# A change to a kernel

A Trainium2 kernel in raw Bass. Each change is traced through the code before it is run; then its result is given, and at the end why.

## The inputs

From the reference program:

~~~python
kernel_name = 'mk_gnn_preln_d4_gnn_r16_ca5f5a'
~~~

The reference program's inputs, by name, type and shape:

~~~text
x: float32 [6250, 128]
src: int32 [206250]
dst: int32 [206250]
edge_attr_10: float32 [206250, 10]
edge_weight: float32 [206250]
L0_gnn_weight: float32 [128, 128]
L0_gnn_bias: float32 [128]
L0_gnn_gamma: float32 [128]
L0_gnn_beta: float32 [128]
L1_gnn_Wq: float32 [128, 128]
L1_gnn_bq: float32 [128]
L1_gnn_Wk: float32 [128, 128]
L1_gnn_bk: float32 [128]
L1_gnn_Wv: float32 [128, 128]
L1_gnn_bv: float32 [128]
L1_gnn_We: float32 [128, 10]
L1_gnn_Wskip: float32 [128, 128]
L1_gnn_bskip: float32 [128]
L1_gnn_gamma: float32 [128]
L1_gnn_beta: float32 [128]
L2_gnn_W: float32 [128, 128]
L2_gnn_b: float32 [128]
L3_gnn_W: float32 [128, 128]
L3_gnn_W_self: float32 [128, 128]
~~~

## The kernel

This version passes the check below. Parts that the changes do not touch are left out, as marked.

~~~python
from contextlib import ExitStack
import concourse.bass as bass
from concourse import mybir
f32, bf16, i32, i16 = mybir.dt.float32, mybir.dt.bfloat16, mybir.dt.int32, mybir.dt.int16
ALU = mybir.AluOpType
ACT = mybir.ActivationFunctionType
AX = mybir.AxisListType
ENG = mybir.EngineType
P = 128
CH = 16
GR = 4
AR = 8
TABLES = 8
MASKED = 1.0e30
NOTHING = 1.0e29
LN_EPS = BN_EPS = 1e-5
def gnn_kernel(nc, x, src, dst, ea, ew, w0, b0, g0, be0, wq, bq, wk, bk, wv, bv, we, wskip, bskip,
               g1, be1, w2, b2, w3, wself, out):
    N, F = x.shape
    E = src.shape[0]
    ED = ea.shape[1]
    assert F == P
    W = (N + P - 1) // P
    NP = W * P
    T = (E + P - 1) // P
    assert T % GR == 0
    GN = T // GR + W - 1
    PB = (GN * GR + P - 1) // P
    PC = PB * P
    GQ = PC // GR
    NCH = PC // CH
    assert NCH % 2 == 0
    X1 = 1 + ED
    FX = F + X1
    XP = 3 * X1
    XX = 3 * XP
    SCALE = float(F) ** -0.5
    FAR = 1 << 13
    assert FAR >= NP + P
    FULL = N // P
    REST = N - FULL * P
    BLK = [(b, min(4, W - b)) for b in range(0, W, 4)]
    NB = len(BLK)
    QB = [(b, min(3, W - b)) for b in range(0, W, 3)]
    NQ = len(QB)
    assert N % 2 == 0
    FW = N // 2
    FP = T + FW - 1
    NBK = (FP + 63) // 64
    FB = NBK // 2
    assert FB * P == FP and FP == NBK * 64
    FA = (FW + P - 1) // P
    J = 2 * W
    HB = 16
    NPL = NBK // 4
    NPRE = NBK - NPL
    PRE_CH = NPRE * 4
    PRE_N = PRE_CH * 4
    PRE_T = NPRE * NB
    HALVES = (NB + 1) // 2
    AK = W + 2
    def dram(name, shape, dt):
        return nc.dram_tensor(name, shape, dt).ap()
    W1 = W + 1
    ROWS = P * W1
    def by_partition(t):
        return t.rearrange("(p w) f -> p w f", p=P)
# ... lines 68 to 81 left out
    bw_d = dram("weighted_blocks", [NPRE, P, W * P], f32)
    sums_d = dram("attention_sums", [(W + AR) * P, FX], f32)
    agg_d = [dram(f"node_sums{l}", [AK * P, F], f32) for l in range(2)]
    ctx = ExitStack()
    with ctx:
        def sb(name, shape, dt=f32):
            return ctx.enter_context(nc.sbuf_tensor(name, shape, dt))
        def sem(name):
            return ctx.enter_context(nc.semaphore(name))
        X = sb("X", [P, W, F])
        NH = max(W * F, CH * FX + CH * P + GR * P + AR * FX)
        NR1 = max((3 * W * FX + 1) // 2, 5 * CH * P, 4 * PC, FB * 2 * P, (3 * W * P + 1) // 2, 2 * TABLES * 4 * P)
        hflat = sb("H", [P, NH])[:, :]
        H = hflat[:, 0:W * F].rearrange("p (w f) -> p w f", f=F)
        HT = sb("HT", [P, max(NP, 2 * P * ED + PC, 2 * PC, 3 * CH * P)])[:, :]
        accflat = sb("ACC", [P, max(W * FX, 2 * PC + FW + 1, 4 * PC, 3 * FP // 2)])[:, :]
        ACC = accflat[:, 0:W * FX].rearrange("p (w f) -> p w f", f=FX)
        r1 = sb("R1", [P, NR1])[:, :]
        R2 = sb("R2", [P, 2 * CH * P], f32)
        G = sb("G", [P, CH, FX])
# ... lines 102 to 127 left out
        WT = sb("WT", [P, 3, P])
        C = sb("C", [P, FX])
        VX = sb("VX", [P, X1])
        VXT = sb("VXT", [X1, P])
        xbias = sb("xbias", [X1, 1])
        r2b = R2[:, :].bitcast(bf16)
        def pairs(ap):
            return ap.rearrange("p (b e) -> p b e", e=P)
# ... lines 136 to 140 left out
        at = 2 * P * ED
# ... lines 142 to 144 left out
        ea_parts = ea_flat.rearrange("p (a j e) -> p j a e", j=3, a=X1)
        assert at + XP * P // 2 <= NH
        rows_srcf = pairs(HT[:, 2 * P * ED:2 * P * ED + PC])
        prep = sb("prep", [P, 4 * PB + 3 * (W - 1)])
# ... lines 149 to 162 left out
        at = P + 5
# ... lines 164 to 174 left out
        at = 0
# ... lines 176 to 182 left out
        at = (at + FA * FB + 1) // 2
# ... lines 184 to 194 left out
        w_first = R2[:, at:at + NBK]
        assert at + NBK <= 2 * CH * P
        fine_rows = r1[:, 0:FB * 2 * P].rearrange("p (b k e) -> p b k e", k=2, e=P)
        fine_dst, fine_src = fine_rows[:, :, 0, :], fine_rows[:, :, 1, :]
# ... lines 199 to 207 left out
        hot_v = r2b[:, 2 * P * HB:2 * P * HB + 2 * J * HB].rearrange("p (u g j q) -> p u g j q", u=2, g=HB // 2, j=J)
        assert 2 * (P + J) * HB <= 4 * CH * P
        ramp = G[:, :, :].rearrange("p j f -> p (j f)").bitcast(bf16)[:, 0:2 * P].rearrange("p (j q) -> p j q", q=2)
        adj = htb[:, 0:2 * W * P].rearrange("p (u w c) -> p u w c", u=2, w=W)
# ... lines 212 to 216 left out
        QT = accflat[:, 0:NP]
        QK = QT.rearrange("p (w n) -> p w n", n=P)
        QX3 = r1b[0:X1, 0:3 * NP].rearrange("p (i m) -> p i m", i=3)
        q_rem = l2[0:X1, 0:2 * 4 * P].rearrange("p (u m) -> p u m", u=2)
        at = 0
        GT = r1[:, at:at + 2 * GR * P].rearrange("p (u j e) -> p u j e", u=2, j=GR)
        at += 2 * GR * P
        GX = r1[0:XX, at:at + AR * GR * P // 2].bitcast(bf16).rearrange("p (u m) -> p u m", u=AR)
        at += AR * GR * P // 2
        masked = r1[:, at:at + 3 * GR * P].rearrange("p (k m) -> p k m", k=3)
        BEHIND = at + 3 * GR * P
        assert BEHIND <= NR1
        penalty = r2b[:, 2 * CH * P:4 * CH * P].rearrange("p (u j e) -> p u j e", u=2, j=CH)
        G_att = [G[:, :, :], hflat[:, 0:CH * FX].rearrange("p (j f) -> p j f", f=FX)]
        at = CH * FX
        locrow = hflat[:, at:at + CH * P].bitcast(bf16).rearrange("p (u m) -> p u m", u=2)
        at += CH * P
        ET = hflat[:, at:at + GR * P].rearrange("p (j n) -> p j n", n=P)
        at += GR * P
        sums = hflat[:, at:at + AR * FX].rearrange("p (j f) -> p j f", f=FX)
        assert at + AR * FX <= NH
        queries = R2[:, 0:AR * P].rearrange("p (j n) -> p j n", n=P)
        extras = [l2[0:XX, j * P // 2:(j + 1) * P // 2].bitcast(bf16) for j in range(AR)]
        winrow = R2[:, 0:PC // 2].bitcast(i16)
        EXT = r1[0:X1, 0:NP]
        FG = (FB + 3) // 4
        ew_rows = l2[:, 0:2 * 4 * P].rearrange("p (u j e) -> p u j e", u=2, j=4)
        w_parts = cols_pc[:, PC:PC + 3 * 2 * P].bitcast(bf16).rearrange("p (k m) -> p k m", k=3)
        at = FP + (NBK * W + 1) // 2
        w_rem = accflat[:, at:at + 4 * P]
        assert at + 4 * P <= accflat.shape[1] and PC + 6 * P <= cols_pc.shape[1]
        BW_load = [o[:, 0:NP] for o in (accflat, r1)]
        BW_here = hflat[:, 0:NP]
        at = NP
        by_node = r1[:, at:at + 3 * 4 * P].rearrange("p (u m) -> p u m", u=3)
        assert at + 3 * 4 * P <= NR1 and FP // 2 + J * HB // 2 <= cols_pc.shape[1] and 5 * J * HB <= 4 * CH * P
        hot_s2 = G[:, :, :].rearrange("p j f -> p (j f)")[:, 0:P * HB].bitcast(bf16).rearrange("p (u g j q) -> p u g j q", u=2, g=HB // 2, j=P)
        ramp2 = G[:, :, :].rearrange("p j f -> p (j f)")[:, P * HB:P * HB + P].bitcast(bf16).rearrange("p (j q) -> p j q", q=2)
        pieces = [r2b[:, k * J * HB:(k + 1) * J * HB] for k in range(5)] + [cols_pc.bitcast(bf16)[:, FP:FP + J * HB]]
        hot_w = [[o.rearrange("p (g j q) -> p g j q", g=HB // 2, j=J) for o in pieces[3 * u:3 * u + 3]] for u in range(2)]
        hot_v2 = l2[:, 0:J * HB // 2].bitcast(bf16).rearrange("p (g j q) -> p g j q", g=HB // 2, j=J)
        h_node = l2[:, J * HB // 2:J * HB // 2 + 2 * P].rearrange("p (u f) -> p u f", u=2)
        blocks = [X[:, :, :].rearrange("p w f -> p (w f)"), HT[:, 0:NP]]
        columns2 = cols_pc[:, 0:320].bitcast(bf16).rearrange("p (u k q) -> p u k q", u=2, k=5)
        at = 0
        pieces_a = []
        for _ in range(7):
            pieces_a.append(accflat[:, at:at + J * HB // 2].bitcast(bf16).rearrange("p (g j q) -> p g j q", g=HB // 2, j=J))
            at += J * HB // 2
        hot_wa, hot_va = [pieces_a[0:3], pieces_a[3:6]], pieces_a[6]
        ramp_a = accflat[:, at:at + P].bitcast(bf16).rearrange("p (j q) -> p j q", q=2)
        at += P
        columns_a = accflat[:, at:at + 320].bitcast(bf16).rearrange("p (u k q) -> p u k q", u=2, k=5)
        at += 320
        staged = [accflat[:, at:at + 8 * P]]
        assert at + 8 * P <= accflat.shape[1]
        at = BEHIND
        hot_sa = r1[:, at:at + P * HB].bitcast(bf16).rearrange("p (u g j q) -> p u g j q", u=2, g=HB // 2, j=P)
        at += P * HB
        staged += [r1[:, at + k * 8 * P:at + (k + 1) * 8 * P] for k in range(3)]
        assert at + 3 * 8 * P <= NR1 and 4 * J * HB == NP == W * F
        H3T = r1[:, 0:NP]
        AGT = hflat[:, 0:NP]
        unordered = sb("unordered", [P, 1], i32)
        psum = ctx.enter_context(nc.psum_tensor("psum", [P, 8, 512], f32))
        def bank4(b):
            return psum[:, b, :].rearrange("p (k f) -> p k f", f=P)
        def dep(s):
            return psum[:, s // 3, (s % 3) * FX:(s % 3 + 1) * FX]
        s_w = sem("weights_loaded")
        s_wt = sem("weights_transposed")
        s_wtc = sem("transposed_weights_copied")
        s_x = sem("x_loaded")
        s_iota = sem("iota_written")
        s_const = sem("constants_written")
        s_padd = sem("dst_table_filled")
        s_pad = sem("src_and_weight_tables_filled")
        s_pade = sem("attribute_table_filled")
        s_linb = sem("linear_src_and_weights_loaded")
        s_lin = sem("linear_edges_loaded")
        s_cmp = sem("orders_edges_boundaries_counted")
        s_cmps = sem("orders_starts_boundaries_summed")
        s_place = sem("places_known")
        s_vp = sem("counting_step")
        s_vp2 = sem("placing_step")
        s_fd = sem("fine_prep_operands_written")
        s_hs = sem("fine_prep_products")
        s_frow = sem("fine_rows_gathered")
        s_fval = sem("fine_rows_are_numbers")
        s_ft = sem("fine_rows_transposed")
        s_ftv = sem("fine_values_copied")
        s_fts = sem("fine_sources_copied")
        s_hinit = sem("first_node_sums_stored")
        s_hsplit = sem("rows_split")
        s_hhi = sem("high_parts_written")
        s_o1 = sem("pair_one_hots_written")
        s_bm = sem("adjacency_built")
        s_ev = sem("adjacency_copied")
        s_ast = [sem("adjacency_stored0"), sem("adjacency_stored1")]
        s_al = [sem(f"weighted_block_then_adjacency_loaded{k}") for k in range(3)]
        s_ag = sem("block_aggregated")
        s_zr = sem("block_parts_added")
# ... lines 319 to 381 left out
        s_nmo = sem("old_maximum_ready")
        s_min = sem("new_maximum_ready")
        s_exp = sem("exponentials_ready")
        s_c = sem("correction_ready")
# ... lines 386 to 390 left out
        s_hv = sem("value_one_hots_written")
        s_wo = sem("weighted_one_hots_written")
# ... lines 393 to 403 left out
        TAIL = T * P - E
        assert 0 < TAIL and 0 < REST
        def fills(t, fill, m, end):
            for r0, r1_, c0 in [(T - 1, T, (P - TAIL) * m)] + [(r, min(r + P, end), 0) for r in range(T, end, P)]:
                for c in range(c0, P * m, P):
                    n = min(P, P * m - c)
                    yield t[r0:r1_, c:c + n], fill[0:r1_ - r0, 0:n]
# ... lines 411 to 413 left out
        WEIGHTS = 16 * (7 + 1 + 9 + 3)
        DST_PADS, PADS, ATTR_PADS = 16 * (1 + len(dst_fills)), 16 * (2 + len(src_ew_fills)), 16 * (1 + len(attr_fills))
        def load_windows(eng, first, n):
            return nc.values_load_multi_w_load_instructions(
                win[0:1, bass.ds(first, n)], engines=[eng], min_val=0, max_val=W - 1,
                skip_runtime_bounds_check_because="a count of at most W - 1 boundaries")[1]
        def load_flag(eng):
            return nc.values_load_multi_w_load_instructions(
                unordered[0:1, 0:1], engines=[eng], min_val=0, max_val=P,
                skip_runtime_bounds_check_because="a count of partitions")[1][0]
        assert PC % CH == 0 and GN >= 2 * AR
        def slot(p):
            return G_att[p // CH % 2][:, p % CH, :]
        def load_places(first, n):
            return nc.values_load_multi_w_load_instructions(
                put[0:1, bass.ds(first, n)], engines=[ENG.SP], min_val=0, max_val=W + AR - 1,
                skip_runtime_bounds_check_because="a window's number, or one of the places after them")[1]
        COLS_READY = 16 * (2 + FG)
        def block_of(i):
            return i // 3 * 4 + i % 3 if i < NPRE else 4 * (i - NPRE) + 3
        def step_of_turn(i, g):
            return 8 * i + 11 + 8 * g // NB
        def turns_in(k):
            i0 = max(0, (k - 18) // 8)
            return [(i, g) for i in range(i0, min(NPRE, i0 + 3)) for g in range(NB) if step_of_turn(i, g) == k]
        STEPS = max(GN + 5, step_of_turn(NPRE - 1, NB - 1) + 1)
# ... lines 440 to 445 left out
        number_of = {what: c for c, what in enumerate(made)}
        assert len(made) == len(number_of) == PRE_N + PRE_T
        def bank_beside(what):
            return (1, 2, 7)[number_of[what] % 3]
        def place_of(t):
            return NB * (4 * (t // NB) + 3) + t % NB
        def builds_after(n):
            m, place_ = n // (4 * NB), n % (4 * NB)
            if m >= NPL:
                return []
            return [PRE_N + 16 * m + u for u in range(16) if 3 * NB * u // 16 + 1 == place_]
        def one_hots_before(n):
            return [(PRE_CH + 4 * m + j, k) for m in range(NPL) for j in range(4) for k in range(5)
                    if 4 * NB * m + 3 * NB * 4 * j // 16 + 1 - 10 + 2 * k == n]
        @block.sync
        def _(sp):
# ... lines 462 to 530 left out
            def load_rows(c):
                if c >= 2:
                    sp.wait_ge(s_mem, c - 1)
                rows = loc_p[c * CH:(c + 1) * CH, :].rearrange("(a j) e -> a (j e)", a=1)
                sp.dma_start(locrow[:, c % 2, :], rows.broadcast_to([P, CH * P])).then_inc(s_lr[c % 2], 16)
            def load_attrs(m):
                if m >= 4:
                    sp.wait_ge(s_use, 2 * m - 6)
                h = m % 2 * CH // 2
                sp.dma_start(G_att[m // 2 % 2][:, h:h + CH // 2, F + 1:FX],
                             ea_p[m * CH // 2:(m + 1) * CH // 2, :].rearrange("j (e a) -> e j a", a=ED)).then_inc(s_ea[m % 4], 16)
            def load_queries(k):
                if k >= AR:
                    sp.wait_ge(s_row, k - AR + 1)
                number = numbers[k % GR]
                sp.dma_start(queries[:, k % AR, :], q_d[:, bass.ds(number, 1), :].rearrange("p a c -> p (a c)")).then_inc(s_qw[k % AR], 16)
                extra = x_d.rearrange("i a (w n) -> (i a) w n", n=P)[:, bass.ds(number, 1), :].broadcast_to([XP, 3, P])
                sp.dma_start(extras[k % AR], extra).then_inc(s_qw[k % AR], 16)
                parts = ea_x[k].rearrange("r j e -> r (j e)").unsqueeze(0).broadcast_to([3, XP, GR * P])
                sp.dma_start(GX[:, k % AR, :], parts).then_inc(s_qw[k % AR], 16)
            def put_sums(k):
                sp.wait_ge(s_acc, k + 1)
                sp.dma_start(sums_d.rearrange("(w n) f -> n w f", n=P)[:, bass.ds(places[k % GR], 1), :].rearrange("n a f -> n (a f)"),
                             sums[:, k % AR, :]).then_inc(s_fl[k % AR], 16)
# ... lines 555 to 567 left out
            def load_columns(i):
                o = columns_a if i < NPRE else columns2
                if i not in (0, 1, NPRE, NPRE + 1):
                    sp.wait_ge(s_wo, 4 * i - 4)
                b = block_of(i)
                sp.dma_start(o[:, i % 2], cols_d[:, :, 64 * b:64 * b + 64]).then_inc(s_pc[i % 2], 16)
            def store_turned(i, h):
                first, end = 8 * P * h, min(NP, 8 * P * (h + 1))
                c = HALVES * i + h
                sp.wait_ge(s_te, NB * i + min(NB, 2 * h + 2))
                sp.dma_start(bw_d[i][:, first:end], staged[c % 4][:, 0:end - first]).then_inc(s_bst[c % 4], 16)
# ... lines 579 to 581 left out
            AHEAD = 8
# ... lines 583 to 615 left out
            def load_block(i):
                if i >= 2:
                    sp.wait_ge(s_tm, NB * (block_of(i - 2) + 1))
                sp.dma_start(BW_load[i % 2], bw_d[i]).then_inc(s_al[i % 2], 16)
# ... lines 620 to 689 left out
            def gather_attrs(k):
                if k == 0:
                    pool.wait_ge(s_pade, ATTR_PADS)
                    pool.wait_ge(s_hsplit, 1)
                if k >= 2:
                    pool.wait_ge(s_eaw[k % 2], 16 * (k // 2))
                    pool.wait_ge(s_arl, 2 * k - 3)
                tile = bass.IndirectOffsetOnAxis(ap=toff[:, k:k + 1], axis=0)
                pool.indirect_dma_start(out=rows_ea[:, k % 2, :], out_offset=None, in_=ea_t, in_offset=tile).then_inc(s_eag[k % 2], 16)
            def gather_weights(r):
                g = r // 4
                if g >= 2:
                    pool.wait_ge(s_ft, 2 * FG + g - 1)
                tile = bass.IndirectOffsetOnAxis(ap=toff_f[:, r:r + 1], axis=0)
                pool.indirect_dma_start(out=ew_rows[:, g % 2, r % 4, :], out_offset=None, in_=ew_t, in_offset=tile).then_inc(s_hx[g % 2], 16)
            def add_nodes(l):
                for b in range(NBK):
                    first = pool.value_load(node0[0:1, b:b + 1], min_val=0, max_val=2 * FW - 2)
                    pool.wait_ge(s_me, l * NBK + b + 1)
                    if l * NBK + b > 0:
                        pool.wait_ge(s_pd, 16 * (l * NBK + b))
                    pool.dma_start(agg_d[l][bass.ds(first, P), :], node_s[:, b % 2, :], accum_op=ALU.add).then_inc(s_pd, 16)
                    if l == 0 and b % 4 == 3 and b // 4 < PB:
                        gather_attrs(b // 4)
                    if l == 0 and b < FB:
                        gather_weights(b)
# ... lines 716 to 734 left out
        def _(v):
            steps = [0]
            def step(ins):
                steps[0] += 1
                ins.then_inc(s_d, 1)
                v.wait_ge(s_d, steps[0])
            def tt(o, a, b, op):
                return v.tensor_tensor(o, a, b, op)
            def ts(o, a, s1, s2, op0, op1=ALU.bypass):
                return v.tensor_scalar(o, a, s1, s2, op0, op1)
            def reduce(o, a, op=ALU.add):
                return v.tensor_reduce(out=o, in_=a, op=op, axis=AX.X)
# ... lines 747 to 784 left out
            def placing(done, base, k, m):
                n = [0]
                def do(ins):
                    n[0] += 1
                    ins.then_inc(done, 1)
                    v.wait_ge(done, base + k * m + n[0])
                return do
            with v.If(load_flag(ENG.DVE) > 0):
                do = placing(s_vp, 0, 0, 0)
                do(ts(next_l, dst_l, 1, None, ALU.logical_shift_right))
                do(v.tensor_copy(hi, next_l))
                do(ts(hi, hi, float(FW), None, ALU.min))
# ... lines 797 to 840 left out
            ends = tile_dst.bitcast(i32)[:, :, P - 1]
            step(ts(ta_i.bitcast(i32), ends, P.bit_length(), None, ALU.logical_shift_right))
            step(ts(tb_i.bitcast(i32), ends, 1, None, ALU.logical_shift_right))
            step(ts(tb_i.bitcast(i32), tb_i.bitcast(i32), P - 1, None, ALU.bitwise_and))
            step(v.tensor_copy(ta, ta_i.bitcast(i32)))
# ... lines 846 to 861 left out
            step(ts(bb_i.bitcast(i32), ba_i.bitcast(i32), P - 1, None, ALU.bitwise_and))
            step(ts(ba_i.bitcast(i32), ba_i.bitcast(i32), P.bit_length() - 1, None, ALU.logical_shift_right))
            step(v.tensor_copy(ba, ba_i.bitcast(i32)))
            step(v.tensor_copy(bb, bb_i.bitcast(i32)))
            step(tt(bnd_c, ba.unsqueeze(2).broadcast_to([P, FA, FB]), iota[:, 0:FB].unsqueeze(1).broadcast_to([P, FA, FB]), ALU.is_equal))
            step(tt(bnd_r, bb.unsqueeze(2).broadcast_to([P, FA, P]), iota[:, :].unsqueeze(1).broadcast_to([P, FA, P]), ALU.is_equal))
            v.sem_inc(s_fd, 1)
            step(ts(halfc_i, iota_i[:, :], 1, None, ALU.logical_shift_right))
            step(v.tensor_copy(halfc, halfc_i))
            step(ts(part_i, iota_p[:, :], 1, None, ALU.bitwise_and))
# ... lines 872 to 902 left out
            PG = (PB + 3) // 4
            v.wait_ge(s_rows, 16 * PB)
            window, local = rows_src.bitcast(i32), rows_dst.bitcast(i32)
            step(ts(local, window, P - 1, None, ALU.bitwise_and))
            step(ts(window, window, P.bit_length() - 1, None, ALU.logical_shift_right))
            step(v.scalar_tensor_tensor(rows_srcf, local, float(W1), window, ALU.mult, ALU.add))
            v.sem_inc(s_srcf, 1)
# ... lines 910 to 914 left out
            v.wait_ge(s_ptd, PG)
            step(ts(fine_sw.bitcast(i32), fine_src.bitcast(i32), P.bit_length() - 1, None, ALU.logical_shift_right))
            step(ts(fine_src.bitcast(i32), fine_src.bitcast(i32), P - 1, None, ALU.bitwise_and))
            step(v.scalar_tensor_tensor(fine_dst, fine_dst.bitcast(i32), float(W), fine_sw.bitcast(i32), ALU.mult, ALU.add))
# ... lines 919 to 921 left out
            step(ts(nl_i.bitcast(i32), node, 1.0, None, ALU.mult))
            step(ts(nw_i.bitcast(i32), nl_i.bitcast(i32), P.bit_length() - 1, None, ALU.logical_shift_right))
            step(ts(nl_i.bitcast(i32), nl_i.bitcast(i32), P - 1, None, ALU.bitwise_and))
            step(v.tensor_copy(nl, nl_i.bitcast(i32)))
# ... lines 926 to 954 left out
            def pair_one_hots(q):
                u, at = q % 2, slice(q * HB, (q + 1) * HB)
                if q >= 2:
                    v.wait_ge(s_bm, 2 * q - 2)
                twos = "p (g q) -> p g q"
                tt(hot_s[:, u], sl_c[:, at].rearrange(twos, q=2).unsqueeze(2).broadcast_to([P, HB // 2, P, 2]),
                   ramp.unsqueeze(1).broadcast_to([P, HB // 2, P, 2]), ALU.is_equal)
                tt(hot_v[:, u], val_c[:, at].rearrange(twos, q=2).unsqueeze(2).broadcast_to([P, HB // 2, J, 2]),
                   ramp[:, 0:J, :].unsqueeze(1).broadcast_to([P, HB // 2, J, 2]), ALU.is_equal).then_inc(s_o1, 1)
            def add_parts(l, b):
                n = l * NBK + b
                v.wait_ge(s_ag, n + 1)
                if n >= 2:
                    v.wait_ge(s_mg, n - 1)
                ts(merge_s[:, b % 2, :], iota[:, :], mcol[:, b:b + 1], None, ALU.is_equal)
                reduce(sum_s[:, b % 2, :], psum[:, 4 + b % 2, 0:3 * F].rearrange("p (k f) -> p f k", k=3)).then_inc(s_zr, 1)
# ... lines 971 to 980 left out
            def attr_rest(k):
                v.wait_ge(s_ahm, 2 * k + 1)
                tt(ea_rem, rows_ea[:, k % 2, :].rearrange("p (e a) -> p a e", a=ED), ea_parts[:, 0, 1:X1, :], ALU.subtract).then_inc(s_arl, 1)
            def attr_low(k):
                v.wait_ge(s_ahm, 2 * k + 2)
                tt(ea_parts[:, 2, 1:X1, :], ea_rem, ea_parts[:, 1, 1:X1, :], ALU.subtract).then_inc(s_arl, 1)
            def weight_parts(g):
                n = min(4, FB - 4 * g) * P
                v.wait_ge(s_fts, FG + g + 1)
                tt(w_rem[:, 0:n], psum[:, 7, 0:n], w_parts[:, 0, 0:n], ALU.subtract).then_inc(s_ftv, 1)
                v.wait_ge(s_ftv, FG + 2 * g + 1)
                step(v.tensor_copy(w_parts[:, 1, 0:n], w_rem[:, 0:n]))
                tt(w_parts[:, 2, 0:n], w_rem[:, 0:n], w_parts[:, 1, 0:n], ALU.subtract).then_inc(s_ftv, 1)
# ... lines 994 to 1011 left out
            def batch_norm(l, use, gamma, beta):
# ... lines 1013 to 1027 left out
                for b, (w0_, n) in enumerate(BLK):
                    v.wait_ge(s_bt, l * NB + b + 1)
                    full = n if w0_ + n < W else n - 1
                    if full:
                        o = X[:, w0_:w0_ + full, :]
# ... lines 1033 to 1053 left out
            step(v.tensor_copy(win[:, :], of_group[0:1, :]))
            step(ts(l2[0:1, 0:P].bitcast(i32), iota_i[0:1, :], AR - 1, None, ALU.bitwise_and))
            step(ts(l2[0:1, P:2 * P], l2[0:1, 0:P].bitcast(i32), float(W), None, ALU.add))
            for first in range(0, GQ, P):
                n = min(P, GQ - first)
                step(tt(turn_of[:, first:first + n], l2[0:1, P:P + n], of_group[0:1, first:first + n], ALU.subtract))
            step(tt(turn_of[:, 0:GQ - 1], turn_of[:, 0:GQ - 1], same_w[0:1, 1:GQ], ALU.mult))
            step(v.memset(turn_of[:, GN - 1:GQ], 0.0))
            step(tt(put[:, :], turn_of, of_group[0:1, :], ALU.add))
            for b, (w0_, n) in enumerate(BLK):
                at = slice(w0_ * P, (w0_ + n) * P)
                rest = q_rem[:, b % 2, 0:n * P]
                v.wait_ge(s_qh, 2 * b + 1)
                v.scalar_tensor_tensor(rest, psum[0:X1, 6 + b % 2, 0:n * P], xbias[:, 0:1], QX3[:, 0, at],
                                       ALU.add, ALU.subtract).then_inc(s_qx, 1)
                v.wait_ge(s_qx, 2 * b + 1)
                step(v.tensor_copy(QX3[:, 1, at], rest))
                tt(QX3[:, 2, at], rest, QX3[:, 1, at], ALU.subtract).then_inc(s_qx, 1)
            v.wait_ge(s_tab, 32)
            v.wait_ge(s_trc, 2 * NB)
            step(v.memset(sums, 0.0))
            for u in range(2):
                step(v.memset(G_att[u][:, :, F:F + 1], 1.0))
            v.sem_inc(s_att, 1)
            oldm, newm, dif, corr = (att[:, k, :] for k in range(4))
            def mask_rows(c):
                v.wait_ge(s_lr[c % 2], 16 * (c // 2 + 1))
                ts(penalty[:, c % 2], pairs(locrow[:, c % 2, :]), row[:, 0:1], MASKED, ALU.not_equal, ALU.mult).then_inc(s_mem, 1)
            def hot_step(q, k):
                i = q // 4
                beside = q < PRE_CH
                u, at = q % 2, slice(q % 4 * HB, (q % 4 + 1) * HB)
                columns = (columns_a if beside else columns2)[:, i % 2, :, at]
                hs = (hot_sa if beside else hot_s2)[:, u]
                hv = hot_va if beside else hot_v2
                hw = (hot_wa if beside else hot_w)[u]
                rp = ramp_a if beside else ramp2
                twos = "p (g q) -> p g q"
                if k == 0:
                    if q % 4 == 0:
                        v.wait_ge(s_pc[i % 2], 16 * (i // 2 + 1))
                    if q >= 2:
                        v.wait_ge(s_wb, 4 * q - 4)
                    tt(hs, columns[:, 1].rearrange(twos, q=2).unsqueeze(2).broadcast_to([P, HB // 2, P, 2]),
                       rp.unsqueeze(1).broadcast_to([P, HB // 2, P, 2]), ALU.is_equal)
                elif k == 1:
                    if q >= 1:
                        v.wait_ge(s_wo, q)
                    tt(hv, columns[:, 0].rearrange(twos, q=2).unsqueeze(2).broadcast_to([P, HB // 2, J, 2]),
                       rp[:, 0:J, :].unsqueeze(1).broadcast_to([P, HB // 2, J, 2]), ALU.is_equal).then_inc(s_hv, 1)
                else:
                    if k == 2:
                        v.wait_ge(s_hv, q + 1)
                    ins = tt(hw[k - 2], hv, columns[:, k].rearrange(twos, q=2).unsqueeze(2).broadcast_to([P, HB // 2, J, 2]), ALU.mult)
                    if k == 4:
                        ins.then_inc(s_wo, 1)
            v.wait_ge(s_qd, 32 * NB)
            step(v.tensor_copy(ramp_a, iota[:, :].unsqueeze(2).broadcast_to([P, P, 2])))
            mask_rows(0)
            for k in range(GN + 5):
                p, q = k - 1, k - 4
                if p in range(GN):
                    if p:
                        v.wait_ge(s_min, p)
                    tt(oldm[:, p % CH:p % CH + 1], newm[:, (p - 1) % CH:(p - 1) % CH + 1], anew[:, p:p + 1], ALU.max).then_inc(s_nmo, 1)
                if q in range(GN):
                    v.wait_ge(s_use, q + 1)
                    v.wait_ge(s_c, q + 1)
                    if q:
                        v.wait_ge(s_acc, q)
                    if q >= AR:
                        v.wait_ge(s_fl[q % AR], 16 * (q // AR))
                    v.scalar_tensor_tensor(sums[:, q % AR, :], sums[:, (q - 1) % AR, :], corr[:, q % CH:q % CH + 1],
                                           psum[:, 6, 0:FX], ALU.mult, ALU.add).then_inc(s_acc, 1)
                if p in range(GN):
                    v.wait_ge(s_row, p + 1)
                    if p >= 3:
                        v.wait_ge(s_et, p - 2)
                    if p * GR % CH == 0:
                        v.wait_ge(s_mem, p * GR // CH + 1)
                    v.wait_ge(s_nmo, p + 1)
                    at = p * GR % CH
                    v.tensor_tensor_reduce(out=masked[:, p % 3, :], in0=psum[:, 3 + p % 2, :],
                                           in1=penalty[:, p * GR // CH % 2, at:at + GR, :].rearrange("p j e -> p (j e)"),
                                           scale=1.0, scalar=oldm[:, p % CH:p % CH + 1],
                                           op0=ALU.add, op1=ALU.min, accum_out=newm[:, p % CH:p % CH + 1]).then_inc(s_min, 1)
                    if k % 4 == 2 and (k // 4 + 1) * CH < GN * GR:
                        mask_rows(k // 4 + 1)
                    v.wait_ge(s_min, p + 1)
                    ts(dif[:, p % CH:p % CH + 1], newm[:, p % CH:p % CH + 1], oldm[:, p % CH:p % CH + 1], stay[:, p:p + 1],
                       ALU.subtract, ALU.min).then_inc(s_dif, 1)
                if k < 2 * PRE_CH:
                    for j in range(2) if k % 2 == 0 else range(2, 5):
                        hot_step(k // 2, j)
            v.wait_ge(s_acc, GN)
            den = lns[:, 0, :]
            for b, (w0_, n) in enumerate(BLK):
                c = next(c for c in range(4) if b < NB * (c + 1) // 4)
                if b == NB * c // 4:
                    at = slice(w0_, min(W, 4 * (NB * (c + 1) // 4)))
                    v.wait_ge(s_ea[c], 16 * len(range(c, (GN + 1) // 2, 4)) + 16)
                    step(ts(den[:, at], ACC[:, at, F], 1.0e-37, None, ALU.max))
                    step(v.reciprocal(den[:, at], den[:, at]))
                o = ACC[:, w0_:w0_ + n, :]
                tt(o, o, den[:, w0_:w0_ + n].unsqueeze(2).broadcast_to([P, n, FX]), ALU.mult).then_inc(s_agn, 1)
            v.wait_ge(s_agn, NB)
            batch_norm(1, 1, cols[:, 5:6], cols[:, 6:7])
            layer_norm(2)
            v.sem_inc(s_h, 1)
            step(v.tensor_copy(ramp2, iota[:, :].unsqueeze(2).broadcast_to([P, P, 2])))
            def add_sources(n):
                w0_, k = BLK[n % NB]
                o = HT[:, w0_ * P:(w0_ + k) * P]
                v.wait_ge(s_tm, n + 1)
                if n < NB:
                    v.tensor_copy(o, psum[:, 5 + n % 3, 0:k * P]).then_inc(s_ta, 1)
                else:
                    v.wait_ge(s_ta, n - NB + 1)
                    tt(o, o, psum[:, 5 + n % 3, 0:k * P], ALU.add).then_inc(s_ta, 1)
# ... lines 1173 to 1177 left out
            def add_blocks(use):
                for b, (w0_, n) in enumerate(BLK):
                    v.wait_ge(s_mo, use * NB + b + 1)
                    o = X[:, w0_:w0_ + n, :]
                    tt(o, o, bank4(2 + b % 2)[:, 0:n, :], ALU.add).then_inc(s_moc, 1)
                v.wait_ge(s_moc, (use + 1) * NB)
# ... lines 1184 to 1197 left out
        def _(t):
            def mm(o, lhs_t, rhs, start=True, stop=True):
                return nc.tensor.matmul(o, lhs_t, rhs, start=start, stop=stop)
            t.wait_ge(s_w, WEIGHTS)
            t.wait_ge(s_const, 1)
            for k, m in enumerate((2, 3, 4)):
                nc.tensor.transpose(bank4(6)[:, k, :], Wm[:, m, :], ident[:, :])
            mm(psum[:, 4, 0:FX], Wm[:, 1, :], C[:, :])
            mm(psum[:, 4, FX:FX + 1], C[:, 0:F], cols[:, 3:4])
            mm(psum[0:X1, 4, FX + 1:FX + 2], C[:, F:FX], cols[:, 3:4])
            nc.tensor.transpose(psum[0:X1, 5, 0:P], VX[:, :], ident[:, :]).then_inc(s_wt, 1)
            t.wait_ge(s_cmp, 1)
# ... lines 1210 to 1238 left out
            PG = (PB + 3) // 4
            t.wait_ge(s_loc, 1)
            def to_columns(a, rows):
                for g in range(PG):
                    n = min(4, PB - 4 * g)
                    for j in range(n):
                        last_ins = nc.tensor.transpose(bank4(g)[:, j, :], rows[:, 4 * g + j, :], ident[:, :])
                    last_ins.then_inc(s_pt, 1)
            assert PG <= 4
            t.wait_ge(s_srcf, 1)
            to_columns(0, rows_srcf)
# ... lines 1250 to 1268 left out
            def build(b, u):
                n = 8 * b + u
                if u % 2 == 0:
                    t.wait_ge(s_o1, n // 2 + 1)
                if n >= 2:
                    t.wait_ge(s_ev, n - 1)
                for k in range(8):
                    q = 8 * (u % 2) + k
                    last_ins = mm(psum[:, 2 * (u % 2) + k // 4, k % 4 * P:k % 4 * P + J],
                                  hot_s[:, n // 2 % 2, q // 2, :, q % 2], hot_v[:, n // 2 % 2, q // 2, :, q % 2])
                last_ins.then_inc(s_bm, 1)
            def aggregate(l, b, block, windows):
                for w in windows:
                    last_ins = mm(psum[:, 4 + b % 2, 0:3 * F], block[:, w, :], H3[:, w, :, :].rearrange("p k f -> p (k f)"),
                                  start=w == 0, stop=w == W - 1)
                if w == W - 1:
                    last_ins.then_inc(s_ag, 1)
            def merge(l, b):
                n = l * NBK + b
                t.wait_ge(s_zr, n + 1)
                if l == 0 and n >= 1:
                    t.wait_ge(s_me, n)
                if l == 1:
                    t.wait_ge(s_me, n - 1)
                mm(psum[:, 6 + b % 2 * l, 0:F], merge_s[:, b % 2, :], sum_s[:, b % 2, :]).then_inc(s_mg, 1)
            def transposes(use, view, given=None, rows=P):
                t.wait_ge(s_trc, use * NB)
                for b, (w0_, n) in enumerate(BLK):
                    if given is not None:
                        t.wait_ge(given, b + 1)
                    if b >= 2:
                        t.wait_ge(s_trc, use * NB + b - 1)
                    for j in range(n):
                        last_ins = nc.tensor.transpose(bank4(b % 2)[0:rows, j, :], view(w0_ + j), ident[:, :])
                    last_ins.then_inc(s_tr, 1)
            def products(use, emit):
                t.wait_ge(s_moc, use * NB)
                for b, (w0_, n) in enumerate(BLK):
                    if b >= 2:
                        t.wait_ge(s_moc, use * NB + b - 1)
                    emit(2 + b % 2, w0_, n).then_inc(s_mo, 1)
            def transposes_back(l):
                t.wait_ge(s_bn, l + 1)
                for b, (w0_, n) in enumerate(BLK):
                    if b >= 2:
                        t.wait_ge(s_btc, l * NB + b - 1)
                    for j in range(n):
                        w = w0_ + j
                        m = min(P, N - w * P)
                        last_ins = nc.tensor.transpose(bank4(4 + b % 2)[0:m, j, :], HT[:, w * P:w * P + m], ident[:, :])
                    last_ins.then_inc(s_bt, 1)
            def turn_weights(g):
                n = min(4, FB - 4 * g)
                t.wait_ge(s_hx[g % 2], 16 * sum(min(4, FB - 4 * h) for h in range(g % 2, g + 1, 2)))
                if g >= 1:
                    t.wait_ge(s_ftv, FG + 2 * g - 1)
                for j in range(n):
                    last_ins = nc.tensor.transpose(bank4(7)[:, j, :], ew_rows[:, g % 2, j, :], ident[:, :])
                last_ins.then_inc(s_ft, 1)
# ... lines 1328 to 1351 left out
            for b, (w0_, n) in enumerate(BLK):
# ... lines 1353 to 1355 left out
                mm(psum[:, 4 + b % 2, 0:n * P], C[:, 0:F], HT[:, w0_ * P:(w0_ + n) * P])
                mm(psum[0:X1, 6 + b % 2, 0:n * P], C[:, F:FX], HT[:, w0_ * P:(w0_ + n) * P]).then_inc(s_q, 1)
            t.wait_ge(s_qx, 2 * NB)
            t.wait_ge(s_qh, 2 * NB)
            t.wait_ge(s_att, 1)
            def wait_for_bank(c):
                if c >= 3:
                    kind, before = made[c - 3]
                    t.wait_ge(s_we if kind == "build" else s_te, before + 1)
            def build_weighted(n):
                beside = n < PRE_N
                q, i = n // 4, n % 4
                hs, hw = (hot_sa, hot_wa) if beside else (hot_s2, hot_w)
                bank = bank_beside(("build", n)) if beside else n % 3
                if i == 0:
                    t.wait_ge(s_wo, q + 1)
                if beside:
                    wait_for_bank(number_of["build", n])
                else:
                    t.wait_ge(s_we, max(PRE_N, n - 2))
                for k in range(4):
                    r = 4 * i + k
                    for part in range(3):
                        last_ins = mm(psum[:, bank, k * P:k * P + J], hs[:, q % 2, r // 2, :, r % 2],
                                      hw[q % 2][part][:, r // 2, :, r % 2], start=part == 0, stop=part == 2)
                last_ins.then_inc(s_wb, 1)
            def turn_beside(i, g):
                w0_, n = BLK[g]
                if g == 0:
                    t.wait_ge(s_we, 16 * i + 16)
                wait_for_bank(number_of["turn", NB * i + g])
                o = blocks[i % 2].rearrange("p (c w) -> p c w", w=W)
                bank = bank_beside(("turn", NB * i + g))
                for j in range(n):
                    last_ins = nc.tensor.transpose(bank4(bank)[:, j, :], o[:, :, w0_ + j], ident[:, :])
                last_ins.then_inc(s_tt, 1)
            for k in range(STEPS):
                turns = turns_in(k)
                if k - 4 in range(GN):
                    t.wait_ge(s_etc, k - 3)
                    if k % 2 == 0:
                        t.wait_ge(s_ea[(k - 4) // 2 % 4], 16 * ((k - 4) // 8 + 1))
                    if k >= 5:
                        t.wait_ge(s_acc, k - 4)
                    for j in range(GR):
                        last_ins = mm(psum[:, 6, 0:FX], ET[:, j, :], slot(GR * (k - 4) + j), start=j == 0, stop=j == GR - 1)
                    last_ins.then_inc(s_use, 1)
                if k - 3 in range(GN):
                    t.wait_ge(s_exp, k - 2)
                    if k >= 4:
                        t.wait_ge(s_etc, k - 3)
                    for j in range(GR):
                        last_ins = nc.tensor.transpose(bank4(5)[:, j, :], masked[:, (k - 3) % 3, j * P:(j + 1) * P], ident[:, :])
                    last_ins.then_inc(s_et, 1)
                if 2 * k - 5 in range(PRE_N):
                    build_weighted(2 * k - 5)
                if k - 1 in range(GN):
                    t.wait_ge(s_gt, k)
                    if k >= 3:
                        t.wait_ge(s_min, k - 2)
                    t.wait_ge(s_qw[(k - 1) % AR], 48 * ((k - 1) // AR + 1))
                    o = psum[:, 3 + (k - 1) % 2, :]
                    mm(o, extras[(k - 1) % AR], GX[:, (k - 1) % AR, :], stop=False)
                    last_ins = mm(o, queries[:, (k - 1) % AR, :], GT[:, (k - 1) % 2, :, :].rearrange("p j e -> p (j e)"), start=False)
                    last_ins.then_inc(s_row, 1)
                if k in range(GN):
                    t.wait_ge(s_g[k % 8], 64 * (k // 8 + 1))
                    if k >= 1:
                        t.wait_ge(s_gt, k)
                    for j in range(GR):
                        last_ins = nc.tensor.transpose(bank4(0)[:, j, :], slot(GR * k + j)[:, 0:F], ident[:, :])
                    last_ins.then_inc(s_t, 1)
                for i, g in turns[0:1]:
                    turn_beside(i, g)
                if 2 * k - 4 in range(PRE_N):
                    build_weighted(2 * k - 4)
                for i, g in turns[1:2]:
                    turn_beside(i, g)
            transposes(2, lambda w: ACC[:, w, 0:F], s_agn)
            transposes(3, lambda w: ACC[:, w, F:FX], rows=X1)
            t.wait_ge(s_trc, 4 * NB)
            def attention_out(bank, w, n):
                nodes = slice(w * P, (w + n) * P)
                o = psum[:, bank, 0:n * P]
                mm(o, WT[:, 0, :], AGT[:, nodes], stop=False)
                mm(o, VXT[:, :], EXT[:, nodes], start=False, stop=False)
                return mm(o, WT[:, 1, :], HT[:, nodes], start=False)
            t.wait_ge(s_x, 96)
            products(1, attention_out)
            transposes_back(1)
            t.wait_ge(s_h, 3)
            t.wait_ge(s_btc, 2 * NB)
            def turn(n):
                w0_, k = BLK[n % NB]
                m = n // NB // 4
                c = NB * m + n % NB
                if n % NB == 0:
                    t.wait_ge(s_we, PRE_N + 16 * m + 16)
                t.wait_ge(s_te, PRE_T + max(0, c - 1))
                o = BW_here.rearrange("p (c w) -> p c w", w=W)
                for j in range(k):
                    last_ins = nc.tensor.transpose(bank4(3 + c % 2)[:, j, :], o[:, :, w0_ + j], ident[:, :])
                last_ins.then_inc(s_tt, 1)
            def send(n):
# ... lines 1460 to 1463 left out
                if b % 4 == 3:
                    c = NB * (b // 4) + n % NB
                    t.wait_ge(s_te, PRE_T + c + 1)
                    weights = by_node[:, c % 3, 0:k * P]
                else:
                    i = b // 4 * 3 + b % 4
                    if n % NB == 0:
# ... lines 1471 to 1482 left out
            def scattered_out(bank, w, n):
                for j in range(n):
                    o = bank4(bank)[:, j, :]
                    mm(o, HT[:, (w + j) * P:(w + j + 1) * P], WT[:, 2, :], stop=False)
                    ins = mm(o, ones[0:1, :], b2row[:, :], start=False)
                return ins
# ... lines 1489 to 1504 left out
            def plain_out(bank, w, n):
                for j in range(n):
                    o = bank4(bank)[:, j, :]
                    mm(o, HT[:, (w + j) * P:(w + j + 1) * P], Wm[:, 5, :], stop=False)
                    ins = mm(o, H3T[:, (w + j) * P:(w + j + 1) * P], Wm[:, 6, :], start=False)
                return ins
            products(3, plain_out)
        @block.scalar
        def _(act):
            def activation(o, a, f, **kw):
                return nc.scalar.activation(o, a, f, **kw)
# ... lines 1516 to 1518 left out
            for o, m in ((C[:, F:F + 1], bk), (VX[:, 0:1], bv), (cols[:, 0:1], b0), (cols[:, 1:2], g0),
                         (cols[:, 2:3], be0), (cols[:, 3:4], bq), (cols[:, 4:5], bskip), (cols[:, 5:6], g1),
                         (cols[:, 6:7], be1)):
                act.dma_start(o, m.rearrange("(p a) -> p a", a=1)).then_inc(s_w, 16)
            act.dma_start(C[:, F + 1:FX], we).then_inc(s_w, 16)
            act.dma_start(VX[:, 1:X1], we).then_inc(s_w, 16)
            act.dma_start(b2row[:, :], b2.rearrange("(a n) -> a n", a=1)).then_inc(s_w, 16)
            act.wait_ge(s_w, WEIGHTS)
            act.wait_ge(s_wt, 1)
            activation(C[:, :], psum[:, 4, 0:FX], ACT.Copy, scale=-SCALE)
            activation(cols[:, 7:8], psum[:, 4, FX:FX + 1], ACT.Copy, scale=-SCALE)
            activation(xbias[:, :], psum[0:X1, 4, FX + 1:FX + 2], ACT.Copy, scale=-SCALE)
            activation(VXT[:, :], psum[0:X1, 5, 0:P], ACT.Copy)
            activation(WT[:, :, :], bank4(6)[:, 0:3, :], ACT.Copy).then_inc(s_wtc, 1)
            def layer_norm(l):
                act.wait_ge(s_lnc, l + 1)
                activation(HT[:, 0:NP], hflat[:, 0:NP], ACT.Square).then_inc(s_lnq, 1)
                act.wait_ge(s_lnv, l + 1)
                activation(lns[:, 2, :], lns[:, 1, :], ACT.Sqrt).then_inc(s_lns, 1)
# ... lines 1538 to 1544 left out
            def copy_nodes(l, b):
                n = l * NBK + b
                act.wait_ge(s_mg, n + 1)
                if n >= 2:
                    act.wait_ge(s_pd, 16 * (n - 1))
                activation(node_s[:, b % 2, :], psum[:, 6 + b % 2 * l, 0:F], ACT.Copy).then_inc(s_me, 1)
            def attr_high(k):
                act.wait_ge(s_eag[k % 2], 16 * (k // 2 + 1))
                if k >= 1:
                    act.wait_ge(s_axw, 16 * GR * k)
                activation(ea_parts[:, 0, 1:X1, :], rows_ea[:, k % 2, :].rearrange("p (e a) -> p a e", a=ED), ACT.Copy).then_inc(s_ahm, 1)
            def attr_middle(k):
                act.wait_ge(s_arl, 2 * k + 1)
                activation(ea_parts[:, 1, 1:X1, :], ea_rem, ACT.Copy).then_inc(s_ahm, 1)
            def weights_high(g):
                n = min(4, FB - 4 * g) * P
                act.wait_ge(s_ft, 2 * FG + g + 1)
                if g >= 1:
                    act.wait_ge(s_vs, 16 * (2 + g))
                activation(w_parts[:, 0, 0:n], psum[:, 7, 0:n], ACT.Copy).then_inc(s_fts, 1)
# ... lines 1565 to 1584 left out
            def copy_blocks(use, o, rows=P):
                for b, (w0_, n) in enumerate(BLK):
                    act.wait_ge(s_tr, use * NB + b + 1)
                    activation(o[:, w0_ * P:(w0_ + n) * P], psum[0:rows, b % 2, 0:n * P], ACT.Copy).then_inc(s_trc, 1)
            def sum_products(use, o, func, bias):
                for b, (w0_, n) in enumerate(BLK):
                    end = min((w0_ + n) * P, N)
                    act.wait_ge(s_mo, use * NB + b + 1)
                    activation(o[:, w0_ * P:end], psum[:, 2 + b % 2, 0:end - w0_ * P], func, bias=bias,
                               accum_out=bsum[:, b:b + 1]).then_inc(s_moc, 1)
            def batch_norm(l, func, scratch):
                act.wait_ge(s_bnc, l + 1)
                activation(scratch[:, 0:N], HT[:, 0:N], ACT.Square, bias=bns[:, 1:2], accum_out=bns[:, 2:3]).then_inc(s_bnq, 1)
                act.wait_ge(s_bnv, l + 1)
                activation(bns[:, 3:4], bns[:, 3:4], ACT.Sqrt).then_inc(s_bns, 1)
                act.wait_ge(s_bna, l + 1)
                activation(HT[:, 0:N], HT[:, 0:N], func, bias=bns[:, 5:6], scale=bns[:, 4:5]).then_inc(s_bn, 1)
# ... lines 1602 to 1618 left out
            def copy_weighted(n):
                act.wait_ge(s_wb, n + 1)
                units = bank4(bank_beside(("build", n)) if n < PRE_N else n % 3)[:, :, 0:J]
                if n < PRE_N:
                    m, i = n // 16, n % 16
# ... lines 1624 to 1627 left out
                    o = blocks[m % 2][:, i * 4 * J:(i + 1) * 4 * J]
                else:
                    m, i = (n - PRE_N) // 16, (n - PRE_N) % 16
                    if i == 0 and m >= 1:
# ... lines 1632 to 1634 left out
            def copy_turned_beside(i, g):
                n = BLK[g][1] * P
                c = HALVES * i + g // 2
                act.wait_ge(s_tt, NB * i + g + 1)
                if g % 2 == 0 and c >= 4:
                    act.wait_ge(s_bst[c % 4], 16 * (c // 4))
                at = g % 2 * 4 * P
                activation(staged[c % 4][:, at:at + n], psum[:, bank_beside(("turn", NB * i + g)), 0:n], ACT.Copy).then_inc(s_te, 1)
            for k in range(STEPS):
# ... lines 1644 to 1649 left out
                if k - 2 in range(GN):
                    p = k - 2
                    act.wait_ge(s_min, p + 1)
                    e = masked[:, p % 3, :]
                    activation(e, e, ACT.Exp, bias=newm[:, p % CH:p % CH + 1], scale=-1.0).then_inc(s_exp, 1)
                    act.wait_ge(s_dif, p + 1)
# ... lines 1656 to 1680 left out
            def copy_turned(n):
                k = BLK[n % NB][1]
                c = NB * (n // NB // 4) + n % NB
                act.wait_ge(s_tt, PRE_T + c + 1)
                if c >= 3:
                    act.wait_ge(s_tm, place_of(c - 3) + 1)
                activation(by_node[:, c % 3, 0:k * P], psum[:, 3 + c % 2, 0:k * P], ACT.Copy).then_inc(s_te, 1)
# ... lines 1688 to 1699 left out
_INS = ["x", "src", "dst", "edge_attr_10", "edge_weight", "L0_gnn_weight", "L0_gnn_bias", "L0_gnn_gamma",
# ... lines 1701 to 1703 left out
def kernel(**inputs):
# ... lines 1705 to 1710 left out
    for name in _INS:
        a = _np.ascontiguousarray(inputs[name])
        arrays[f"in_{name}_dram"] = a
        args.append(nc.dram_tensor(f"in_{name}_dram", a.shape, _mybir.dt.from_np(a.dtype), kind="ExternalInput").ap())
    shape = inputs["x"].shape
    args.append(nc.dram_tensor("out_0_dram", shape, _mybir.dt.float32, kind="ExternalOutput").ap())
# ... lines 1717 to 1720 left out
~~~

## The check

Each version is built for the chip and then run in the instruction-level simulator with its race detector on. The run must end, and the outputs must be finite and agree with the reference within bounds. A version can fail by a data race, a semaphore race, a deadlock, NaN or inf, wrong values, a read of memory that it has not written, or a refusal by the build. The simulator fills memory that was never written with NaN and refuses most reads of bytes that still belong to an earlier tile.

## Change 1, to the kernel above

~~~diff
--- before.py
+++ after.py
@@ -283,6 +283,10 @@
             return psum[:, b, :].rearrange("p (k f) -> p k f", f=P)
         def dep(s):
             return psum[:, s // 3, (s % 3) * FX:(s % 3 + 1) * FX]
+        words_p = psum[:, 6, FX + 1:FX + 1 + 320].rearrange("p (u k) -> p u k", u=2)
+        columns_p = psum[:, 6, FX + 1:FX + 1 + 320].bitcast(bf16).rearrange("p (u k q) -> p u k q", u=2, k=5)
+        words_a = columns_a.rearrange("p u k q -> p u (k q)").bitcast(i32)
+        assert FX + 1 + 320 <= 512
         s_w = sem("weights_loaded")
         s_wt = sem("weights_transposed")
         s_wtc = sem("transposed_weights_copied")
@@ -1083,7 +1087,7 @@
                 i = q // 4
                 beside = q < PRE_CH
                 u, at = q % 2, slice(q % 4 * HB, (q % 4 + 1) * HB)
-                columns = (columns_a if beside else columns2)[:, i % 2, :, at]
+                columns = (columns_p if beside else columns2)[:, i % 2, :, at]
                 hs = (hot_sa if beside else hot_s2)[:, u]
                 hv = hot_va if beside else hot_v2
                 hw = (hot_wa if beside else hot_w)[u]
@@ -1092,6 +1096,8 @@
                 if k == 0:
                     if q % 4 == 0:
                         v.wait_ge(s_pc[i % 2], 16 * (i // 2 + 1))
+                        if beside:
+                            step(ts(words_p[:, i % 2].bitcast(i32), words_a[:, i % 2], 0, None, ALU.logical_shift_right))
                     if q >= 2:
                         v.wait_ge(s_wb, 4 * q - 4)
                     tt(hs, columns[:, 1].rearrange(twos, q=2).unsqueeze(2).broadcast_to([P, HB // 2, P, 2]),
~~~

### Trace

1. Hunks in order.
 - Hunk 1 adds the views `words_p` and `columns_p` over `psum[:, 6, FX + 1:FX + 1 + 320]`, and `words_a` over `columns_a` as int32. It asserts `FX + 1 + 320 <= 512`.
 - Hunk 2 makes `columns` come from `columns_p` instead of `columns_a` for `beside` steps. Its users are the `tt` instructions of `hot_step`, now reading PSUM bank 6.
 - Hunk 3 adds, at `k == 0` and `q % 4 == 0`, a `step(ts(...))` that shifts `words_a` by 0 into `words_p`. It writes bank 6 and increments and waits on `s_d`.

2. Shapes. `columns_a` is 320 fp32 words, that is 640 bf16 as (2, 5, 64), so 160 words per `u`. `words_p` is (2, 160) words and `words_a[:, i % 2]` is 5*64/2 = 160 int32. The counts agree, and `columns_p` as (2, 5, 64) covers the same bytes. With F = 128 and FX = 129 + ED, the region lies above the `0:FX` used by the accumulator, within the 512 words guarded by the assert.

3. Legality. The new write has a 4-byte dtype, at a word-aligned start, and a shift passes raw bits. The bf16 reads are element-aligned. Does any instruction get two PSUM inputs, which the Trainium skill's PSUM page says returns zeros for the second? `tt(hs, columns[:, 1], rp)` has `ramp_a` in SBUF; `hv` pairs with `rp`; `hw` pairs `hv` (SBUF) with `columns`. Each has one PSUM input.

4. Who writes the bytes first? At q = 0, `s_pc[0]` reaches 16, then `step` writes `words_p[:, 0]` and waits on its `s_d` increment before `hs` is built. For q = 1..3 the same half is reused; q = 4 fills half 1 after `s_pc[1]`. At q = 8 half 0 is rewritten, and `s_wo` waits at earlier `k == 1` steps cover the readers of q = 3. The DMA reload of `columns_a` waits `4 * i - 4` of `s_wo`, later than the copy of block i-2. No unwritten read results.

5. Who else uses bank 6 during the loop? TensorE: `mm(psum[:, 6, 0:FX], ET[:, j, :], slot(...))`, at its own k when `k - 4 in range(GN)`. VectorE: the `sums` update reading `psum[:, 6, 0:FX]`. Bytes are disjoint from the new region. The question is whether TensorE writing and VectorE reading or writing bank 6 can overlap. The Trainium skill's PSUM page states that two engines on one bank and 32-partition quadrant at once raise a collision even at disjoint columns, and asks for semaphore guards by bank. All operands span 128 partitions.

6. First trips. TensorE at k = 4 writes bank 6 after `s_etc` >= 1; the `s_acc` wait begins only at `k >= 5`. `s_etc` 1 follows the transpose of tile 0, which follows `s_exp` 1, which follows `s_min` 1, given by VectorE at its k = 1. TensorE has also met `s_wo` >= 1 through `build_weighted(0)`, so q = 0 is finished. VectorE at k = 2 and 3 runs `hot_step(1, 0..4)`, reading `columns_p` in bank 6. What holds TensorE k = 4 behind these? Its earlier waits in k = 3 are `s_min` 1, `s_etc`, `s_row`-side loads and `s_wo` 1 for builds 1 and 2 (q = 0). None needs `s_wo` 2. In the other direction, VectorE waits `s_use` 1 only at its k = 4, after those reads. Nothing printed orders the pair.

7. Middle trip, k = 20. VectorE issues the `sums` update for q = 16, making `s_acc` 17, then `masked`, then `hot_step(10, 0..1)` on bank 6. TensorE at k = 21 needs `s_etc` 18, `s_acc` 17 and an attribute load. `s_etc` 18 descends from `s_min` 18, given at VectorE k = 18. So matmuls for tile 17 may write bank 6 while the hot steps of VectorE k = 20 read it. The refill at q = 12 (VectorE k = 24) is a write in the same position: after `s_acc` 21 is given, TensorE k = 25 is free to start.

8. Could matmul start flags damage the staged data? The skill says `first_mm` clears bits, not data, so unraced values survive. `s_d` keeps a single incrementing engine and an in-order count, so no semaphore race or deadlock arises from the added step. Bank 6's earlier query products are behind `s_qx`, `s_qh` and `s_qd`. Parts of `copy_weighted` are left out; its printed banks are 1, 2 and 7.

9. Weighing: shapes, legality and initial writes close. The shared bank 6 does not: the dependency chain leaves TensorE writes and VectorE accesses unordered from the first tile onward. The forecast is a PSUM bank conflict reported as a race. The remaining doubt is whether the detector counts disjoint columns of one bank.

Verdict before the run: it fails with a data race (chance of passing: 9 in 100).

### Result

The version failed with a data race.

~~~text
PsumBankConflict: PSUM bank conflict (core 0): PE WRITE(psum) and the earlier DVE READ(psum) both use PSUM bank 6, partitions 0-31, and nothing orders them: the earlier instruction is DVE instruction #1039 and engine PE is only synchronized with DVE instructions through #1032.
Prior Instruction I-22755 : DVE TensorTensor wait:S[weighted_one_hots_written]>=1 out=[dt.bfloat16@ACC_set+9408:[[15360, 128], [1, 1568]]] in=[dt.bfloat16@psum_set+6440:[[8192, 128], [2, 8], [0, 98], [1, 2]], dt.bfloat16@ACC_set+10976:[[15360, 128], [0, 8], [1, 196]]] op=AluOpType.is_equal  update:S[value_one_hots_written]++1
Current Instruction I-45192 :  PE Matmult wait:S[attrs_loaded_then_sums_back0]>=16 out=[dt.float32@psum_set+3072:[[4096, 128], [1, 139]]] in=[dt.float32@G_set:[[2224, 128], [1, 139]], dt.float32@H_set+4272:[[6272, 128], [1, 128]]] start_tensor_calc=True stop_tensor_calc=False tile_size=(128, 128) tile_position=(0, 0) 
~~~

## Trying a fix

Steps 6 and 7 found this fault. The message's PE Matmult writes `psum_set+3072`, bank 6, and waits `s_ea[0]` >= 16, so it is the k = 4 matmul. The DVE read at `psum_set+6440` is a `hot_step` `k == 1` read of `columns_p`. The repair must hold each such matmul behind the preceding VectorE turn; `s_hv` and `s_wo` already count it.

~~~diff
--- before.py
+++ after.py
@@ -1404,4 +1404,6 @@
                     if k >= 5:
                         t.wait_ge(s_acc, k - 4)
+                    if k - 1 < 2 * PRE_CH:
+                        t.wait_ge(s_hv if k % 2 else s_wo, (k - 1) // 2 + 1)
                     for j in range(GR):
                         last_ins = mm(psum[:, 6, 0:FX], ET[:, j, :], slot(GR * (k - 4) + j), start=j == 0, stop=j == GR - 1)
~~~

Before turn k, TensorE now waits for VectorE turn k - 1: `s_hv` covers a refill, `hs` and `hv`, and `s_wo` covers the products. VectorE already waits `s_use` before its own turn, so both directions close. VectorE turn k needs at most builds from TensorE turn k, so the printed waits form no cycle. Left-out SP or ScalarE ordering could still deadlock, and a hidden fault over the staged PSUM values is possible; both seem less likely than a pass. Chance of passing: 82 in 100.

The patched version passed the check.

The pass confirms that the two waits order the bank without a deadlock. It does not show which later turns would have raced unpatched; the patched version was not run on a chip. The patch cures the fault and gives up the overlap of each bank 6 matmul with the preceding turn's hot steps. The forecast's "at most builds from TensorE turn k" is too narrow: VectorE turn k also needs that turn's `s_use` and `s_row`. It left SP and ScalarE lines as an open risk.

## Why change 1 failed

Two engines may not use one PSUM bank and quadrant unordered, even at disjoint columns. The rule comes from the message and agrees with the Trainium skill's PSUM page. Before the change the hot steps read `columns_a` in SBUF, and `s_use` and `s_acc` ordered the `sums` update. A chip would be harmed where the accesses overlap: the page says collisions raise an error and readers mostly get wrong data.

The trace in hindsight. The forecast was right. Step 6 decided it, naming VectorE k = 2 and TensorE k = 4, exactly the message's pair. Step 6 has two false details: "`s_wo` 1 for builds 1 and 2" — that wait stands under `if i == 0`, so of builds 0 to 2 only build 0 waits, at k = 2; and its waits in k = 3 include "`s_etc`" — both printed `s_etc` waits need k >= 4. Its list for k = 3 also leaves out the waits on `s_exp`, `s_gt` and `s_g`. None of this weakens the conclusion. The descent of `s_etc` from the transpose, in steps 6 and 7, rests on left-out scalar lines; the message's #1032 shows only that nothing TensorE had waited for covered the read at #1039. The result settles step 9's doubt: disjoint columns of one bank do count. The failing run stopped before step 7's middle trip; the patched version passed with that trip ordered, and its pass agrees with step 8 that start flags leave the staged values intact. Step 8's list of the printed banks of `copy_weighted` holds only for `n < PRE_N`: for later builds the code prints `n % 3`, which also gives bank 0, and none of these is bank 6. Step 7 also has a false detail: at k = 21 TensorE waits for no attribute load, because the `s_ea` wait stands under `if k % 2 == 0`; the wait that covers tiles 16 and 17 comes at k = 20, and the step's conclusion does not depend on it.

To carry over. When data is moved into unused columns of a PSUM bank, check every other engine's access to that bank and quadrant for a semaphore order with each new access; disjoint columns give no protection.
